# A change to a kernel

A Trainium2 kernel in raw Bass. Each change is traced through the code before it is run; then its result is given, and at the end why.

## The inputs

From the reference program:

~~~python
kernel_name = 'mk_gnn_preln_d4_gnn_r8_0139c0'
~~~

The reference program's inputs, by name, type and shape:

~~~text
x: float32 [12500, 64]
src: int32 [212500]
dst: int32 [212500]
edge_attr_16: float32 [212500, 16]
edge_attr_64: float32 [212500, 64]
L0_gnn_We_w: float32 [64, 64]
L0_gnn_We_b: float32 [64]
L0_gnn_eps: float32 [1, 1]
L0_gnn_W1: float32 [64, 128]
L0_gnn_b1: float32 [128]
L0_gnn_W2: float32 [128, 64]
L0_gnn_b2: float32 [64]
L1_gnn_W_m1: float32 [144, 64]
L1_gnn_b_m1: float32 [64]
L1_gnn_W_m2: float32 [64, 64]
L1_gnn_b_m2: float32 [64]
L1_gnn_W_u1: float32 [128, 64]
L1_gnn_b_u1: float32 [64]
L1_gnn_W_u2: float32 [64, 64]
L1_gnn_b_u2: float32 [64]
L1_gnn_gamma: float32 [64]
L1_gnn_beta: float32 [64]
L2_gnn_theta_w: float32 [64, 64]
L2_gnn_theta_b: float32 [64]
L2_gnn_phi_w: float32 [64, 64]
L2_gnn_phi_b: float32 [64]
L3_gnn_ws0: float32 [64, 128]
L3_gnn_wn0: float32 [64, 128]
L3_gnn_b0: float32 [128]
L3_gnn_ws1: float32 [128, 128]
L3_gnn_wn1: float32 [128, 128]
L3_gnn_b1: float32 [128]
L3_gnn_ws2: float32 [128, 64]
L3_gnn_wn2: float32 [128, 64]
L3_gnn_b2: float32 [64]
~~~

## The kernel

This version passes the check below. Parts that the changes do not touch are left out, as marked.

~~~python
import numpy as np
import concourse.bass as bass
from concourse import mybir
from contextlib import ExitStack
N = 12500
E = 212500
D = 64
H = 128
P = 128
LN_EPS = 1e-5
U = 16
HALF = U // 2
# ... lines 13 to 22 stand in the diff
ROWS = CHUNKS * P
COLS = ROWS + P
C7 = 7
NLOOP = CHUNKS // C7
# ... lines 27 to 32 stand in the diff
ALU = mybir.AluOpType
ACT = mybir.ActivationFunctionType
AX = mybir.AxisListType
PACK = dict(ident=(128, 128), iota=(128, 128), wet=(64, 128), w1=(64, 128), b1=(128, 1), w2=(128, 64), b2=(128, 64),
# ... lines 37 to 39 left out
            sb1=(128, 128), wn1=(128, 128), wns2=(128, 128), sb2=(128, 64), zero=(128, 1), index=(128, 1))
# ... lines 41 to 45 left out
def gnn(nc, x_in, src_in, dst_in, next_in, dstrow_in, prevrow_in, ea_in, ef_in, pack_in, out):
    ctx = ExitStack()
    with ctx:
        def sb(name, shape, dt=F32):
            return ctx.enter_context(nc.sbuf_tensor(name, shape, dt))
        def sem(name):
            return ctx.enter_context(nc.semaphore(name))
        widths = [D, D, D, D, H, D]
        table = [nc.dram_tensor(f"table{k}", (ROWS, w), F32).ap() for k, w in enumerate(widths)]
        table_nm = [t.rearrange("(p c) f -> p (c f)", p=P) for t in table]
# ... lines 56 to 62 left out
        agg = sb("agg", [P, COLS])
        big = sb("big", [P, COLS])
        x_nm = sb("x_nm", [P, CHUNKS * D])
        h_nm = sb("h_nm", [P, CHUNKS * D])
        src_idx = sb("src_idx", [P, NT + U], I32)
        base = sb("base", [1, NT + HALF], I32)
        rel = sb("rel", [P, NT + HALF], BF16)
        rel_end = sb("rel_end", [P, NT + HALF], BF16)
        deg = sb("deg", [P, CHUNKS])
        rdeg = sb("rdeg", [P, CHUNKS, 1])
        no_in = sb("no_in", [P, CHUNKS, 1])
        idxw = sb("idxw", [P, U], I32)
# ... lines 75 to 82 left out
        PS = ctx.enter_context(nc.psum_tensor("PS", [P, 8 * 512], F32))
        def w(name):
            r, c = PACK[name]
            return W[0:r, AT[name]:AT[name] + c]
        def carve(*sizes):
            at, got = 0, []
# ... lines 89 to 93 left out
        def bank(b, n=512, o=0, rows=P):
            return PS[0:rows, b * 512 + o:b * 512 + o + n]
        def n3(ap):
            return ap.rearrange("p (c f) -> p c f", c=C7)
        msg_f, rest, S_f = arena[:, 0:U * H], arena[:, U * D:AR - U * P], arena[:, AR - U * P:AR]
        S = S_f.rearrange("p (t w) -> p t w", t=U)
        gathered = [sem(f"gathered{j}") for j in range(U)]
        phase = sem("phase")
# ... lines 102 to 110 stand in the diff
            landed_before.append([n + FULL + (j < TAIL) for j, n in enumerate(landed_before[-1])])
        class Pass:
            def __init__(self, k, name, rows):
                self.k, self.rows, self.width = k, rows, widths[k]
# ... lines 115 to 120 stand in the diff
        PL0, PL1, PL2, PL3a, PL3b, PL3c = (Pass(k, n, r) for k, (n, r) in enumerate(
            [("l0", P), ("l1", D + 1), ("l2", D), ("l3a", D), ("l3b", H), ("l3c", D)]))
        rows_ready = [sem(f"row_s{h}") for h in range(2)]
        rows_summed = [sem(f"row_summed{h}") for h in range(2)]
        rows_added = [sem(f"row_added{h}") for h in range(2)]
        for ps, n in ((PL3a, "l3a"), (PL3b, "l3b"), (PL3c, "l3c")):
            ps.rows_landed = [sem(f"{n}_rows_landed{h}") for h in range(2)]
            ps.turns = (ps.k - 3) * QUADS
            ps.turns_s = (ps.k - 3) * (QUADS + 1)
        PL1.used = sem("l1_used")
# ... lines 131 to 136 stand in the diff
        row_at = {who: row_f[0:1, 4 * P + k * P:5 * P + k * P].bitcast(I32).rearrange("p (h r) -> p h r", h=2)
                  for k, who in enumerate(("sp", "act"))}
        rows_of = {"sp": range(0, QROWS), "act": range(QROWS, P)}
        row_engine = {"sp": mybir.EngineType.SP, "act": mybir.EngineType.Activation}
        row_idx_in = {who: [sem(f"{who}_row_idx_in{h}") for h in range(2)] for who in ("sp", "act")}
        def row_numbers_in(eng, who, n, h):
            r = rows_of[who]
            eng.dma_start(row_at[who][:, h, :], row_idx[bass.ds(n, 1), r[0]:r[-1] + 1]
                          ).then_inc(row_idx_in[who][h], 16)
        def row_loads(eng, ps, who, h, quarter):
            at = slice(quarter * 16, quarter * 16 + 16)
            _, rows = nc.values_load_multi_w_load_instructions(
# ... lines 149 to 153 left out
        def row_turn(eng, ps, who, q, h, between=None):
            eng.wait_ge(rows_summed[h], q + ps.turns + 1)
            eng.wait_ge(row_idx_in[who][h], q * 16 + (ps.k - 3) * (QUADS + 1) * 16 + 16)
# ... lines 157 to 163 left out
        def row_numbers_done(eng, ps, who):
            for h in range(2):
                eng.wait_ge(row_idx_in[who][h], (ps.k - 2) * (QUADS + 1) * 16)
# ... lines 167 to 182 left out
        def pool_gathers(pool, ps, used, unit):
            n, q = U // unit, 4 // unit
            with pool.Fori(0, NIT) as i:
                for g in range(4):
# ... lines 187 to 189 left out
                    hold(pool)
                    for j in range(4 * g, 4 * g + 4):
                        pool.indirect_dma_start(
                            out=ps.msg[:, j, :], out_offset=None, in_=table[ps.k],
# ... lines 194 to 200 stand in the diff
            idx_in(sp, ps, i + 1, half)
        def next_idx_summed(sp, ps, i, half):
            sp.wait_ge(ps.summed, i * U + half * HALF + HALF + U)
            hold(sp)
            idx_in(sp, ps, i + 1, half)
        def tile_landed(eng, ps, i, j):
            eng.wait_ge(gathered[j], i * 16 + (landed_before[ps.k][j] + 1) * 16)
        def half_landed(eng, ps, i, half):
            for j in range(half * HALF, (half + 1) * HALF):
                tile_landed(eng, ps, i, j)
        def dve_bases(columns):
            _, b = nc.values_load_multi_w_load_instructions(
                base[0:1, columns], engines=[mybir.EngineType.DVE], min_val=0, max_val=N,
# ... lines 214 to 222 stand in the diff
                dve.wait_ge(ps.summed, i * U + j + 1 + U)
                dve.wait_ge(ps.added, i * U + j + 4)
                win = agg[0:ps.rows, bass.ds(b[first + j], P)]
                dve.tensor_tensor(out=win, in0=acc_slot(j, ps.rows), in1=win, op=ALU.add).then_inc(ps.added, 1)
# ... lines 227 to 246 left out
        out_stored = sem("out_stored")
# ... lines 248 to 259 left out
        win = big[:, 0:U * D].rearrange("p (t f) -> p t f", t=U)
# ... lines 261 to 270 left out
        class Stage:
            def __init__(self, name, on=None, turns=NLOOP, **steps):
                self.steps = {who: names.split() for who, names in steps.items()}
                on = on or {}
                self.sem = {who: on[who].sem[who] if who in on else sem(f"{name}_{who}") for who in steps}
                self.base = {who: on[who].end[who] if who in on else 0 for who in steps}
                self.end = {who: self.base[who] + (turns + 1) * len(names) for who, names in self.steps.items()}
                self.told = {who: 0 for who in steps}
            def start(self, eng, who):
                if who in self.sem:
                    eng.sem_inc(self.sem[who], len(self.steps[who]))
            def done(self, ins, who, name):
                names = self.steps[who]
                assert names[self.told[who] % len(names)] == name, (who, name)
                self.told[who] += 1
                ins.then_inc(self.sem[who], 1)
            def after(self, eng, i, *whos):
                for what in whos:
                    who, name = what.rstrip("<").split(".")
                    k = len(self.steps[who])
                    ahead = 0 if what.endswith("<") else k
                    eng.wait_ge(self.sem[who], i * k + self.base[who] + ahead + self.steps[who].index(name) + 1)
        def skewed(eng, who, stages, body, count=NLOOP):
            n = len(stages)
            for stage in stages:
                stage.start(eng, who)
            for k in range(n - 1):
                body(k, *(k - j >= 0 for j in range(n)))
            with eng.Fori(n - 1, count) as k:
                body(k, *[True] * n)
            for k in range(count, count + n - 1):
                body(k, *(k - j < count for j in range(n)))
            barrier(eng, who)
        NORM = "{0}sum {0}centred {0}sumsq {0}var {0}rstd {0}normed"
        AX0 = Stage("ax0", turns=NLOOP // 2, dve=NORM.format("") + " tab", act="squared std")
        AX1 = Stage("ax1", turns=NLOOP // 2, dve=NORM.format("") + " tab", act="squared std", sp="stored")
        AY = Stage("ay", turns=NLOOP // 2, pe="HT0 HT1", act="hT0 hT1")
        B0 = Stage("b0", pe="Z", act="zT", pool="zero xb", on=dict(pe=AY, act=AX0))
        B1 = Stage("b1", pe="O", dve="x", on=dict(dve=AX0))
        BY = Stage("by", act="squared std", dve=NORM.format(""), pool="even odd", on=dict(act=AX1, dve=AX1))
        BT = Stage("bt", pe="HT TAB", act="hT hT2 tab", sp="stored", on=dict(act=AY))
        C0 = Stage("c0", pe="H1T RU", act="hc hc2 agT h1T h1T2 rT rT2", pool="zero hb", on=dict(pe=B0, act=B0, pool=B0))
        C1 = Stage("c1", pe="O", act="vsquared vstd", dve="v0 v " + NORM.format("v"), pool="scaled shifted x",
                   on=dict(pe=B1, act=BY, dve=B1, pool=BY))
        CY = Stage("cy", act="squared std", dve="sum centred sumsq var rstd normed2 normed", on=dict(act=BT, dve=BY))
        CT = Stage("ct", pe="HT THPH", act="hT hT2", on=dict(pe=BT))
        CU = Stage("cu", act="tab", dve="diff", sp="stored")
        D0 = Stage("d0", act="aggc", pool="zero", on=dict(act=C0, pool=C0))
# ... lines 319 to 334 stand in the diff
        tb2 = tb2_f.rearrange("p (h c f) -> p h c f", h=2, c=C7)
# ... lines 336 to 343 stand in the diff
        def ncol(i):
            return bass.ds(i * NC, NC)
        NA = C7 // 2 * P + P
        NB = NC - NA
# ... lines 348 to 352 left out
        def half_of(c):
            return (0, c) if c < NA // P else (D, c - NA // P)
        in_pairs = (0, 4, 1, 5, 2, 6, 3)
        def halves():
# ... lines 357 to 362 stand in the diff
            sp.dma_start(W[:, :], pack_in).then_inc(s_load_x, 16)
            sp.dma_start(x_nm[:, :], x_in).then_inc(s_load_x, 16)
            sp.dma_start(src_idx[:, 0:NT], src_in).then_inc(s_load, 16)
            sp.dma_start(base[:, 0:NT], dst_in[0:1, :]).then_inc(s_load, 16)
            for k, a in enumerate((dst_in, next_in, dstrow_in, prevrow_in, dst_in[0:1, :].to_broadcast([P, NT]))):
                sp.dma_start(big[:, k * NT:(k + 1) * NT].bitcast(I32), a).then_inc(s_load, 16)
            barrier(sp, "sp")
            def store_loop(lp, what, src, dst, n, count=NLOOP):
                with sp.Fori(0, count) as i:
                    lp.after(sp, i, what)
# ... lines 373 to 379 stand in the diff
            barrier(sp, "sp")
            def attributes_in(i, h):
                sp.wait_ge(PL0.summed, i * U + (h + 1) * HALF)
                sp.dma_start(ea_f[:, h * HALF * D:(h + 1) * HALF * D],
                             ea_in[bass.ds((i * 2 + h) * P, P), :]).then_inc(ea_in_sem[h], 16)
                sp.dma_start(ef[0:16, h, :], ef_in[:, bass.ds((i * 2 + h) * HALF * P, HALF * P)]
                             ).then_inc(ef_in_sem[h], 16)
            def terms_out(i, h):
                sp.wait_ge(ew_sb, i * 2 + h + 3)
                sp.dma_start(ew_dram[bass.ds((i * 2 + h) * P, P), :], ews[:, h, :]).then_inc(ew_stored, 16)
                sp.wait_ge(ew_stored, i * 32 + h * 16 + 16)
                sp.sem_inc(ew_free, 1)
# ... lines 392 to 403 left out
            sp.dma_start(dst_dram[ROWS:ROWS + P, :], agg[:, ROWS:ROWS + D]).then_inc(s_mask, 16)
# ... lines 405 to 415 left out
            def first_idx(ps):
                idx_in(sp, ps, 0, 0)
                idx_in(sp, ps, 0, 1)
# ... lines 419 to 424 left out
                sp.sem_inc(BT.sem["sp"], 1)
# ... lines 426 to 450 left out
            sp.dma_start(deg_dram[0:1, :], agg[D:D + 1, 0:ROWS]).then_inc(s_load, 16)
# ... lines 452 to 456 left out
            def mask_in(i, h):
                sp.wait_ge(scanned, i * 4 + h * 2 + 2)
                sp.dma_start(mask[:, h, :], mask_dram[0:1, bass.ds((i * 2 + h) * HALF * P, HALF * P)]
                             .to_broadcast([D, HALF * P])).then_inc(mask_in_sem[h], 16)
# ... lines 461 to 470 left out
            def idx_pass(ps):
                row_numbers_in(sp, "sp", 0, 0)
                row_numbers_in(sp, "sp", 1, 1)
                with sp.Fori(0, QUADS) as q:
                    for h in range(2):
# ... lines 476 to 494 stand in the diff
        def _(pool):
            pool.memset(src_idx[:, NT:NT + U], 0).then_inc(s_zero, 1)
            pool.memset(base[:, NT:NT + HALF], 0).then_inc(s_zero, 1)
            pool.memset(rel[:, NT:NT + HALF], 0.0).then_inc(s_zero, 1)
            pool.memset(rel_end[:, NT:NT + HALF], 0.0).then_inc(s_zero, 1)
            pool.wait_ge(s_zero, 4)
            pool.memset(agg[D:P, :], 0.0).then_inc(s_zero, 1)
# ... lines 502 to 516 stand in the diff
                stage.done(ins, "pool", name)
                stage.after(pool, i, "pool." + name)
            def spread_row(name):
                return w(name).rearrange("p (c f) -> p c f", c=1).to_broadcast([P, C7, D])
# ... lines 521 to 524 left out
                    on_pool(B0, k, "zero", pool.tensor_copy(agg[:, ncol(k)], w("zero").to_broadcast([P, NC])))
# ... lines 526 to 540 left out
                    C0.done(pool.tensor_copy(agg[0:D, ncol(k)], w("zero")[0:D].to_broadcast([D, NC])), "pool", "zero")
# ... lines 542 to 555 left out
            def loop_d(k, x, v, y, t):
                if v:
                    on_pool(D1, k - 1, "clear", pool.tensor_copy(kept, w("zero").to_broadcast([P, NF])))
                if x:
                    D0.after(pool, k, "act.aggc")
                    on_pool(D0, k, "zero", pool.tensor_copy(agg[0:D, ncol(k)], w("zero")[0:D].to_broadcast([D, NC])))
                if v:
                    D1.after(pool, k - 1, "dve.kept")
# ... lines 564 to 576 stand in the diff
            def copy(lp, i, name, dst, src, *waits, func=ACT.Copy, **kw):
                lp.after(act, i, *waits)
                lp.done(act.activation(dst, src, func, **kw), "act", name)
# ... lines 580 to 599 left out
            act.sem_inc(ew_sb, 2)
# ... lines 601 to 686 left out
            def back_copy(i, g):
                act.wait_ge(back_t, i * 4 + g + 3)
                act.wait_ge(PL2.summed, i * U + 4 * g + 12)
                act.activation(back[:, g % 2, :], bank(4 + g % 2, 4 * D), ACT.Copy).then_inc(back_sb, 1)
            act.sem_inc(back_sb, 2)
# ... lines 692 to 709 left out
            def row_pass(ps):
                row_numbers_in(act, "act", 0, 0)
                row_numbers_in(act, "act", 1, 1)
                with act.Fori(0, QUADS) as q:
# ... lines 714 to 754 stand in the diff
            count = [0]
            def setup(ins):
                count[0] += 1
                ins.then_inc(s_setup, 1)
                dve.wait_ge(s_setup, count[0])
            def chain(lp, i, name, ins):
                lp.done(ins, "dve", name)
                lp.after(dve, i, "dve." + name)
# ... lines 763 to 771 left out
            def norm_scale(lp, i, dst, pre="", relu=True, xc=xc, stat=stat):
# ... lines 773 to 775 left out
                if relu:
                    ins = dve.scalar_tensor_tensor(out=dst, in0=xc, scalar=0.0, in1=rstd.to_broadcast([P, C7, D]),
                                                   op0=ALU.max, op1=ALU.mult)
                else:
                    ins = dve.tensor_tensor(dst, xc, rstd.to_broadcast([P, C7, D]), ALU.mult)
                chain(lp, i, pre + "normed", ins)
            def bcast(name, n=D):
                return w(name).rearrange("p (c f) -> p c f", c=1).to_broadcast([P, C7, n])
# ... lines 784 to 799 left out
                    chain(lp, k, "tab", dve.tensor_tensor(a_tb[:, h], a_hs[:, h], bcast("we_b"), ALU.add))
            dve.wait_ge(s_load, 7 * 16)
            dst, nxt, dstrow, prevrow, base_b = (big[:, k * NT:(k + 1) * NT].bitcast(I32) for k in range(5))
            f0, f1 = big[:, 5 * NT:6 * NT], big[:, 6 * NT:7 * NT]
# ... lines 804 to 812 left out
            def sum_pass(ps):
                dve.sem_inc(ps.added, 4)
                setup(dve.tensor_copy(iota_ps, w("iota")))
                dve_s(dve, ps, 0, rel, range(HALF))
                with dve.Fori(0, NIT) as i:
                    b = dve_bases(bass.ds(i * U, U))
                    for j in range(U):
                        dve_add(dve, ps, b, i, [j])
                        dve_s(dve, ps, i, rel, [j + HALF])
# ... lines 822 to 834 stand in the diff
                                      scalar1=rel[:, bass.ds(q * 2 + ROW_AT + h, 1)],
                                      scalar2=None, op0=ALU.is_equal).then_inc(rows_ready[h], 1)
                def row_add(q, h, done):
                    b = dve_bases(bass.ds(q * 2 + ROW_AT + h, 1))
                    dve.wait_ge(rows_summed[h], q + ps.turns + 2)
                    dve.wait_ge(ps.added, done + 4)
                    win = agg[0:ps.rows, bass.ds(b[0], P)]
                    dve.tensor_tensor(out=win, in0=bank(4 + h, P, 0, ps.rows), in1=win, op=ALU.add
                                      ).then_inc(rows_added[h], 1)
                    row_s(q + 1, h)
                def row_is_in(q, h):
                    return lambda: dve.wait_ge(rows_added[h], q + ps.turns + 2)
# ... lines 847 to 854 left out
                dve.sem_inc(ps.added, 4)
                if ps is PL3a:
                    dve.sem_inc(rows_added[0], 1)
                    dve.sem_inc(rows_added[1], 1)
                setup(dve.tensor_copy(iota_ps, w("iota")))
                dve_s(dve, ps, 0, rel, range(HALF))
                row_s(0, 0)
                row_s(0, 1)
# ... lines 863 to 871 stand in the diff
            setup(dve.tensor_scalar(rel_end[:, 0:NT], rel_f, -1.0, None, ALU.add))
            setup(dve.tensor_tensor(m_f, dstrow, prevrow, ALU.is_equal))
            setup(dve.tensor_scalar(m_f, m_f, -0.5, 3.3895313892515355e38, ALU.add, ALU.mult))
            setup(dve.tensor_scalar(mask_f, m_f, 2.0, None, ALU.mult))
            by_row = dstrow.rearrange("q (c e) -> q c e", e=P)
            dve.tensor_tensor(relrow_f.rearrange("q (c e) -> q c e", e=P), by_row,
                              by_row[:, :, 0:1].to_broadcast([P, NT // P, P]), ALU.subtract).then_inc(s_mask, 1)
# ... lines 879 to 911 left out
            setup(dve.tensor_copy(iota_ps, w("iota")))
# ... lines 913 to 992 left out
            def loop_d(k, x, v, y, t):
# ... lines 994 to 1009 left out
                if y:
# ... lines 1011 to 1013 left out
                    norm_scale(DY, m, hs)
            skewed(dve, "dve", (D0, D1, DY, DT), loop_d)
            def mean_and_self(first, nextone, k):
# ... lines 1017 to 1053 stand in the diff
            def mm(out_, lhsT, rhs, start=True, stop=True):
                return pe.matmul(out_, lhsT, rhs, start=start, stop=stop)
            def transposes(dst_bank, src3, rows_in, cols_in):
                hold(pe)
                for c in range(C7):
                    last = pe.transpose(bank(dst_bank, rows_in, c * rows_in, cols_in), src3(c),
                                        w("ident")[0:rows_in, 0:rows_in])
                return last
# ... lines 1062 to 1069 left out
            def sum_tiles(ps, i, js, message, waits=None):
                for j in js:
                    if waits:
                        waits(j)
                    pe.wait_ge(ps.s_ready, i * U + j + 1)
                    pe.wait_ge(ps.added, i * U + j + 1)
                    mm(acc_slot(j, ps.rows), message(j), S[:, j, :]).then_inc(ps.summed, 1)
            pe.sem_inc(PL0.summed, U)
            pe.sem_inc(ew_free, 2)
            with pe.Fori(0, NIT) as i:
                for h in range(2):
                    pe.wait_ge(ef_in_sem[h], i * 16 + 16)
                    pe.wait_ge(ew_sb, i * 2 + h + 1)
                    for t in range(HALF):
                        last = mm(bank(4 + h, D, t * D), ef[0:17, h, t * P:(t + 1) * P], w("wc"))
# ... lines 1085 to 1208 left out
            def back_and_sums(i, g):
# ... lines 1210 to 1212 left out
                for j in range(4):
                    last = pe.transpose(bank(4 + g % 2, D, j * D), run[:, g % 2, j * P:(j + 1) * P],
# ... lines 1215 to 1229 left out
            def loop_d(k, x, v, y, t):
# ... lines 1231 to 1235 left out
                if v:
# ... lines 1237 to 1240 left out
                    for c in range(C7):
                        last = pe.transpose(bank(0, D, c * D), aggc[0:D, chunk(c)], w("ident")[0:D, 0:D])
                    D1.done(last, "pe", "T")
                if t:
                    DT.after(pe, r, "act.hT", "act.self<")
                    for c in range(C7):
                        last = mm(bank(4, H, c * H), hT[0:D + 1, chunk(c)], w("ws0"))
                    DT.done(last, "pe", "SELF")
            skewed(pe, "pe", (D0, D1, DY, DT), loop_d)
            def sage_pass(ps):
                def regular(i, js):
                    sum_tiles(ps, i, js, lambda j: ps.msg[:, j, :], waits=lambda j: tile_landed(pe, ps, i, j))
                def row_sum(q, h):
                    pe.wait_ge(ps.rows_landed[h], q * (P * 16) + P * 16)
                    pe.wait_ge(rows_ready[h], q + ps.turns_s + 1)
                    pe.wait_ge(rows_added[h], q + ps.turns + 1)
                    mm(bank(4 + h, P, 0, ps.rows), row_msg[:, h, 0:ps.width], row_S[:, h, :]
                       ).then_inc(rows_summed[h], 1)
                def quad(q, first):
                    regular(q * 4, range(U))
                    if not first:
                        row_sum(q - 1, 1)
                    regular(q * 4 + 1, range(U))
# ... lines 1264 to 1324 stand in the diff
           L1_gnn_W_u2, L1_gnn_b_u2, L1_gnn_gamma, L1_gnn_beta, L2_gnn_theta_w, L2_gnn_theta_b, L2_gnn_phi_w,
           L2_gnn_phi_b, L3_gnn_ws0, L3_gnn_wn0, L3_gnn_b0, L3_gnn_ws1, L3_gnn_wn1, L3_gnn_b1, L3_gnn_ws2,
           L3_gnn_wn2, L3_gnn_b2):
    import concourse.bacc as bacc
# ... lines 1329 to 1331 left out
    def tiles(v):
        return np.ascontiguousarray(v.reshape(NT, P).T)
    def rows(v):
# ... lines 1335 to 1347 left out
    parts = dict(
        ident=eye, iota=np.broadcast_to(np.arange(P, dtype=np.float32), (P, P)),
# ... lines 1350 to 1360 left out
        sb1=every(L3_gnn_b1, H), wn1=a(L3_gnn_wn1), wns2=np.concatenate([a(L3_gnn_wn2), a(L3_gnn_ws2)], axis=1),
        sb2=every(L3_gnn_b2, D), zero=np.zeros((P, 1), np.float32),
# ... lines 1363 to 1378 left out
~~~

## The check

Each version is built for the chip and then run in the instruction-level simulator with its race detector on. The run must end, and the outputs must be finite and agree with the reference within bounds. A version can fail by a data race, a semaphore race, a deadlock, NaN or inf, wrong values, a read of memory that it has not written, or a refusal by the build. The simulator fills memory that was never written with NaN and refuses most reads of bytes that still belong to an earlier tile.

## Change 1, to the kernel above

~~~diff
--- before.py
+++ after.py
@@ -13,10 +13,12 @@
 NT = -(-E // (P * U)) * U
 NIT = NT // U
 FULL = 100
-QUADS = FULL // 4
+QUADS = FULL // 4 - 1
 ROW_TILES = 2 * QUADS
 TAIL = -(-E // P) - FULL * U - ROW_TILES
-ROW_AT = FULL * U + TAIL
+ROW_AT = 0
+GATHERS = FULL * U + TAIL
+LATE = QUADS * 4 * U
 QROWS = P // 2
 assert 0 < TAIL < U
 CHUNKS = -(-N // P)
@@ -27,6 +29,11 @@
 NC = C7 * P
 NF = C7 * D
 assert C7 * NLOOP == CHUNKS
+def tiles_before(k, ahead=0):
+    return min(-(-(NC * (k + 1) + E - N) // P) - ahead, -(-E // P) - ahead)
+def slot_at(k):
+    return min(GATHERS, LATE + -(-(k * (GATHERS - LATE)) // (NLOOP - 1) // 4) * 4)
+assert all(slot_at(k) >= tiles_before(k, ROW_TILES) for k in range(NLOOP))
 F32 = mybir.dt.float32
 BF16 = mybir.dt.bfloat16
 I32 = mybir.dt.int32
@@ -102,9 +109,11 @@
         phases = dict(sp=0, act=0, pool=0, dve=0, pe=0)
         def hold(eng):
             eng.nop(nofuse=True)
-        def barrier(eng, who):
+        def arrive(eng, who):
             phases[who] += 1
             eng.drain().then_inc(phase, 1)
+        def barrier(eng, who):
+            arrive(eng, who)
             eng.wait_ge(phase, 5 * phases[who])
         landed_before = [[k * NIT for j in range(U)] for k in range(4)]
         for k in range(2):
@@ -115,6 +124,7 @@
                 self.msg = (msg_f[:, 0:U * self.width]).rearrange("p (t f) -> p t f", t=U)
                 self.idx_ready = [sem(f"{name}_idx_ready{h}") for h in range(2)]
                 self.s_ready = sem(f"{name}_s_ready")
+                self.first = ROW_TILES if k > 2 else 0
                 self.summed = sem(f"{name}_summed")
                 self.used = self.summed
                 self.added = sem(f"{name}_added")
@@ -131,6 +141,19 @@
         PL2.used = sem("l2_used")
         def acc_slot(T, rows):
             return bank((2, 3, 6, 7)[T % 4], P, 0, rows)
+        def late_slot(t, rows):
+            return bank(6 + t // 4 % 2, P, t % 4 * P, rows)
+        def late_slots(who, stages, eng, body, tiles, more):
+            for stage in stages:
+                stage.start(eng, who)
+            at = LATE
+            for k in range(NLOOP + more):
+                if k < NLOOP:
+                    tiles(at, slot_at(k))
+                    at = slot_at(k)
+                body(k)
+        def turn_of(k, late):
+            return k - late if 0 <= k - late < NLOOP else None
         row_f = arena[:, U * H:AR - U * P]
         row_msg = row_f[:, 0:2 * H].rearrange("p (h f) -> p h f", h=2)
         row_S = row_f[:, 2 * H:2 * H + 2 * P].rearrange("p (h w) -> p h w", h=2)
@@ -194,7 +217,7 @@
                             in_offset=bass.IndirectOffsetOnAxis(ap=idxw[:, j:j + 1], axis=0)
                         ).then_inc(gathered[j], 16)
         def idx_in(sp, ps, i, half):
-            sp.dma_start(idxw[:, half * HALF:(half + 1) * HALF], src_idx[:, bass.ds(i * U + half * HALF, HALF)]
+            sp.dma_start(idxw[:, half * HALF:(half + 1) * HALF], src_idx[:, bass.ds(i * U + ps.first + half * HALF, HALF)]
                          ).then_inc(ps.idx_ready[half], 16)
         def next_idx(sp, ps, i, half):
             half_landed(sp, ps, i, half)
@@ -214,9 +237,11 @@
                 skip_runtime_bounds_check_because="dst holds node numbers below N, the padding N")
             return b
         iota_ps = bank(0, P)
-        def dve_s(dve, ps, i, column, js):
+        def dve_s(dve, ps, i, column, js, numbers=None):
+            if numbers is None:
+                numbers = w("iota") if ps is PL2 else iota_ps
             for j in js:
-                dve.tensor_scalar(out=S[:, j % U, :], in0=w("iota") if ps is PL2 else iota_ps, scalar1=column[:, bass.ds(i * U + j, 1)],
+                dve.tensor_scalar(out=S[:, j % U, :], in0=numbers, scalar1=column[:, bass.ds(i * U + ps.first + j, 1)],
                                   scalar2=None, op0=ALU.is_equal).then_inc(ps.s_ready, 1)
         def dve_add(dve, ps, b, i, js, first=0):
             for j in js:
@@ -319,16 +344,14 @@
         D1 = Stage("d1", pe="T", dve="y keep kept", pool="clear x", on=dict(pe=C0, dve=C1, pool=C1))
         DY = Stage("dy", act="squared std", dve=NORM.format(""), sp="stored", on=dict(act=C1, dve=CY))
         DT = Stage("dt", pe="HT SELF", act="hT self", on=dict(pe=C1, act=CY))
-        E0 = Stage("e0", act="aggc", pool="zero", on=dict(act=D0, pool=D0))
-        E1 = Stage("e1", pe="M", dve="mean sum", on=dict(pe=D1, dve=D1))
+        E1 = Stage("e1", pe="M", dve="mean sum", act="zero", on=dict(pe=D1, dve=D1, act=D0))
         E2 = Stage("e2", pe="ZT", act="z", sp="stored", on=dict(pe=DT, act=DY))
         E3 = Stage("e3", pe="SELF", act="zT", dve="self", on=dict(pe=CT, act=CT, dve=CU))
-        F0 = Stage("f0", act="aggc", pool="zero", on=dict(act=E0, pool=E0))
-        F1 = Stage("f1", pe="M", dve="mean sum", on=dict(pe=E1, dve=E1))
+        F1 = Stage("f1", pe="M", dve="mean sum", act="zero", on=dict(pe=E1, dve=E1, act=E1))
         F2 = Stage("f2", pe="ZT", act="z", on=dict(pe=E2, act=E2))
         F3 = Stage("f3", pe="BOTH", act="zT", on=dict(pe=E3, act=E3))
         F4 = Stage("f4", act="tab", dve="self", sp="stored", on=dict(dve=E3))
-        GX = Stage("gx", pe="T", act="aggc", dve="mean sum x")
+        GX = Stage("gx", pe="T", dve="mean sum x")
         (hc_f, uT, zT, xc_f, sq_f, hs_f, hT, tb_f, v_f, r1) = carve(
             NF, NC, NC, NF, NF, NF, NC, NF, NF, NC)
         tb2_f = arena[:, AR - NC:AR]
@@ -336,8 +359,9 @@
         hc, xc, sq, hs, tb, vv = (n3(a) for a in (hc_f, xc_f, sq_f, hs_f, tb_f, v_f))
         a_xc, a_sq, a_hs, a_tb = (a.rearrange("p (h c f) -> p h c f", h=2, c=C7) for a in carve(*[2 * NF] * 4))
         a_tb_f = arena[:, 6 * NF:8 * NF]
-        aggc, z_f, zr_f, zT3, kept = uT, r1, zT, hT, zT[:, 0:NF]
-        zs_f = tb2_f
+        aggc, kept = uT, zT[:, 0:NF]
+        z_f, zs_f, zr_f, zT3 = (h_nm[:, k * NC:(k + 1) * NC] for k in range(4))
+        late_tb, late_v_f = n3(h_nm[:, 4 * NC:4 * NC + NF]), h_nm[:, 0:NF]
         zr = zr_f.rearrange("p (c f) -> p c f", c=C7)
         def nf(i):
             return bass.ds(i * NF, NF)
@@ -357,6 +381,7 @@
             return [(0, 512), (512, NC)]
         def chunk(c, n=P):
             return slice(c * n, (c + 1) * n)
+        s_tab = {lp: sem(f"rows_stored{n}") for n, lp in enumerate((AX1, BT, CU, DY, E2, F4))}
         block = ctx.enter_context(nc.Block())
         @block.sync
         def _(sp):
@@ -373,7 +398,6 @@
                     sp.dma_start(dst[:, bass.ds(i * n, n)], src).then_inc(s_tab[lp], 16)
                     sp.wait_ge(s_tab[lp], i * 16 + 16)
                     sp.sem_inc(lp.sem["sp"], 1)
-            s_tab = {lp: sem(f"rows_stored{n}") for n, lp in enumerate((AX1, BT, CU, DY, E2, F4))}
             for lp in s_tab:
                 lp.start(sp, "sp")
             store_loop(AX1, "dve.tab", a_tb_f, table_nm[0], 2 * NF, NLOOP // 2)
@@ -476,19 +500,41 @@
                         row_turn(sp, ps, "sp", q, h,
                                  lambda c: next_idx_summed(sp, ps, q * 4 + h * 2 + c // 2, c % 2))
                 row_numbers_done(sp, ps, "sp")
-                barrier(sp, "sp")
+            def late_idx(ps, then=None):
+                def tiles(frm, to):
+                    for t in range(frm, to):
+                        if t % HALF == HALF - 1 and t < FULL * U:
+                            next_idx_summed(sp, ps, t // U, t % U // HALF)
+                    if to == GATHERS and then:
+                        sp.wait_ge(ps.summed, GATHERS + U)
+                        first_idx(then)
+                return tiles
+            def store(stage, what, n, src, dst, width):
+                stage.after(sp, n, what)
+                sp.dma_start(dst[:, n * width:(n + 1) * width], src).then_inc(s_tab[stage], 16)
+                sp.wait_ge(s_tab[stage], n * 16 + 16)
+                sp.sem_inc(stage.sem["sp"], 1)
+            def slot_e(k):
+                n = turn_of(k, 3)
+                if n is not None:
+                    store(E2, "act.z", n, zr_f, table_nm[4], NC)
+            def slot_f(k):
+                n = turn_of(k, 5)
+                if n is not None:
+                    store(F4, "act.tab", n, late_tb, table_nm[5], NF)
+            def slot_g(k):
+                n = turn_of(k, 2)
+                if n is not None:
+                    GX.after(sp, n, "dve.x")
+                    sp.dma_start(out[:, n * NF:(n + 1) * NF], x_nm[:, n * NF:(n + 1) * NF]).then_inc(out_stored, 16)
             idx_pass(PL3a)
-            first_idx(PL3b)
-            store_loop(E2, "act.z", zr_f, table_nm[4], NC)
+            late_slots("sp", (), sp, slot_e, late_idx(PL3a, PL3b), 3)
             barrier(sp, "sp")
             idx_pass(PL3b)
-            first_idx(PL3c)
-            store_loop(F4, "act.tab", tb_f, table_nm[5], NF)
+            late_slots("sp", (), sp, slot_f, late_idx(PL3b, PL3c), 5)
             barrier(sp, "sp")
             idx_pass(PL3c)
-            with sp.Fori(0, NLOOP) as i:
-                GX.after(sp, i, "dve.x")
-                sp.dma_start(out[:, nf(i)], x_nm[:, nf(i)]).then_inc(out_stored, 16)
+            late_slots("sp", (), sp, slot_g, late_idx(PL3c), 2)
             sp.wait_ge(out_stored, 16 * NLOOP)
             barrier(sp, "sp")
         @block.gpsimd
@@ -502,15 +548,7 @@
             pool.memset(agg[0:D, ROWS:COLS], 0.0).then_inc(s_zero, 1)
             pool.wait_ge(s_zero, 6)
             barrier(pool, "pool")
-            def zeros(stage, i, *consumers):
-                stage.after(pool, i, *consumers)
-                stage.done(pool.tensor_copy(agg[:, ncol(i)], w("zero").to_broadcast([P, NC])), "pool", "zero")
             barrier(pool, "pool")
-            def zero_loop(stage, *consumers):
-                stage.start(pool, "pool")
-                with pool.Fori(0, NLOOP) as i:
-                    zeros(stage, i, *consumers)
-                barrier(pool, "pool")
             pool_gathers(pool, PL0, PL0.used, 1)
             barrier(pool, "pool")
             def on_pool(stage, i, name, ins):
@@ -564,13 +602,12 @@
                     on_pool(D1, k - 1, "x", pool.tensor_tensor(x_nm[:, nf(k - 1)], kept, x_nm[:, nf(k - 1)], ALU.add))
             skewed(pool, "pool", (D0, D1, DY, DT), loop_d)
             pool_gathers_rows(pool, PL3a)
-            barrier(pool, "pool")
-            zero_loop(E0, "act.aggc")
+            arrive(pool, "pool")
+            pool.wait_ge(s_tab[E2], 16 * NLOOP)
             pool_gathers_rows(pool, PL3b)
-            barrier(pool, "pool")
-            zero_loop(F0, "act.aggc")
+            arrive(pool, "pool")
+            pool.wait_ge(s_tab[F4], 16 * NLOOP)
             pool_gathers_rows(pool, PL3c)
-            barrier(pool, "pool")
             barrier(pool, "pool")
         @block.scalar
         def _(act):
@@ -714,41 +751,39 @@
                     for h in range(2):
                         row_turn(act, ps, "act", q, h)
                 row_numbers_done(act, ps, "act")
-                barrier(act, "act")
+            def no_tiles(frm, to):
+                pass
             skewed(act, "act", (D0, D1, DY, DT), loop_d)
             row_pass(PL3a)
-            def loop_e(k, e0, e1, e2, e3):
-                if e3:
-                    E2.after(act, k - 3, "pe.ZT")
-                    copy(E3, k - 3, "zT", zT3, bank(2, NC), "pe.SELF<")
-                if e2:
-                    E1.after(act, k - 2, "dve.sum")
-                    copy(E2, k - 2, "z", zr_f, zs_f, "pe.ZT<", "sp.stored<", func=ACT.Relu)
-                if e0:
-                    if e1:
-                        E1.after(act, k - 1, "pe.M")
-                    copy(E0, k, "aggc", aggc[0:D], agg[0:D, ncol(k)])
-            skewed(act, "act", (E0, E1, E2, E3), loop_e)
+            def cleared(stage, n):
+                copy(stage, n, "zero", agg[:, n * NC:(n + 1) * NC], w("zero").to_broadcast([P, NC]), "pe.M")
+            def slot_e(k):
+                if (n := turn_of(k, 3)) is not None:
+                    E2.after(act, n, "pe.ZT")
+                    copy(E3, n, "zT", zT3, bank(2, NC), "pe.SELF<")
+                if (n := turn_of(k, 2)) is not None:
+                    E1.after(act, n, "dve.sum")
+                    copy(E2, n, "z", zr_f, zs_f, "pe.ZT<", "sp.stored<", func=ACT.Relu)
+                if (n := turn_of(k, 1)) is not None:
+                    cleared(E1, n)
+            late_slots("act", (E1, E2, E3), act, slot_e, no_tiles, 3)
+            barrier(act, "act")
             row_pass(PL3b)
-            def loop_f(k, f0, f1, f2, f3, f4):
-                if f3:
-                    F2.after(act, k - 3, "pe.ZT")
-                    copy(F3, k - 3, "zT", zT3, bank(2, NC), "pe.BOTH<")
-                if f4:
-                    F3.after(act, k - 4, "pe.BOTH")
-                    copy(F4, k - 4, "tab", tb, n3(bank(4, NC))[:, :, 0:D], "sp.stored<")
-                if f2:
-                    F1.after(act, k - 2, "dve.sum")
-                    copy(F2, k - 2, "z", zr_f, zs_f, "pe.ZT<", func=ACT.Relu)
-                if f0:
-                    if f1:
-                        F1.after(act, k - 1, "pe.M")
-                    copy(F0, k, "aggc", aggc, agg[:, ncol(k)])
-            skewed(act, "act", (F0, F1, F2, F3, F4), loop_f)
+            def slot_f(k):
+                if (n := turn_of(k, 3)) is not None:
+                    F2.after(act, n, "pe.ZT")
+                    copy(F3, n, "zT", zT3, bank(2, NC), "pe.BOTH<")
+                if (n := turn_of(k, 4)) is not None:
+                    F3.after(act, n, "pe.BOTH")
+                    copy(F4, n, "tab", late_tb, n3(bank(4, NC))[:, :, 0:D], "sp.stored<")
+                if (n := turn_of(k, 2)) is not None:
+                    F1.after(act, n, "dve.sum")
+                    copy(F2, n, "z", zr_f, zs_f, "pe.ZT<", func=ACT.Relu)
+                if (n := turn_of(k, 1)) is not None:
+                    cleared(F1, n)
+            late_slots("act", (F1, F2, F3, F4), act, slot_f, no_tiles, 4)
+            barrier(act, "act")
             row_pass(PL3c)
-            GX.start(act, "act")
-            with act.Fori(0, NLOOP) as i:
-                copy(GX, i, "aggc", aggc[0:D], agg[0:D, ncol(i)], "pe.T<")
             barrier(act, "act")
         @block.vector
         def _(dve):
@@ -822,13 +857,12 @@
                 barrier(dve, "dve")
             def row_sums_pass(ps):
                 def regular(i, js, after_row=None):
-                    b = dve_bases(bass.ds(i * U, len(js)))
+                    b = dve_bases(bass.ds(i * U + ps.first, len(js)))
                     for j in js:
                         if j == 0 and after_row:
                             after_row()
                         dve_add(dve, ps, b, i, [j])
-                        if len(js) == U or j + HALF < TAIL:
-                            dve_s(dve, ps, i, rel, [j + HALF])
+                        dve_s(dve, ps, i, rel, [j + HALF])
                 def row_s(q, h):
                     dve.wait_ge(rows_summed[h], q + ps.turns + 1)
                     dve.tensor_scalar(out=row_S[:, h, :], in0=iota_ps,
@@ -863,9 +897,20 @@
                 quad(0, True)
                 with dve.Fori(1, QUADS) as q:
                     quad(q, False)
-                regular(FULL, range(TAIL))
-                row_add(QUADS - 1, 1, FULL * U + TAIL)
-                barrier(dve, "dve")
+                row_add(QUADS - 1, 1, LATE)
+            def late_adds(ps):
+                def tiles(frm, to):
+                    for t in range(frm, to):
+                        if t == frm or t % U == 0:
+                            n = min(U - t % U, to - t)
+                            b, t0 = dve_bases(slice(ps.first + t, ps.first + t + n)), t
+                        dve.wait_ge(ps.summed, min(t // 4 * 4 + 4, GATHERS) + U)
+                        dve.wait_ge(ps.added, t + 4)
+                        win = agg[0:ps.rows, bass.ds(b[t - t0], P)]
+                        dve.tensor_tensor(out=win, in0=late_slot(t, ps.rows), in1=win, op=ALU.add).then_inc(ps.added, 1)
+                        if t + HALF < GATHERS:
+                            dve_s(dve, ps, t // U, rel, [t % U + HALF], w("iota"))
+                return tiles
             dve.memset(ef_f[:, :], 1.0).then_inc(s_ones, 1)
             setup(dve.tensor_tensor(m_f, dst, nxt, ALU.not_equal))
             setup(dve.scalar_tensor_tensor(out=rel_f, in0=rel_f, scalar=1.0, in1=m_f, op0=ALU.add, op1=ALU.mult))
@@ -1017,37 +1062,40 @@
                 first.after(dve, k, "pe.M")
                 chain(first, k, "mean", dve.tensor_tensor(
                     z_f.rearrange("p (c f) -> p c f", c=C7), bank(0, NC).rearrange("p (c f) -> p c f", c=C7),
-                    rdeg[:, bass.ds(k * C7, C7), :].to_broadcast([P, C7, H]), ALU.mult))
+                    rdeg[:, k * C7:(k + 1) * C7, :].to_broadcast([P, C7, H]), ALU.mult))
                 nextone.after(dve, k, "act.z<")
                 chain(first, k, "sum", dve.tensor_tensor(zs_f, z_f, big[:, ncol(k)], ALU.add))
-            def loop_e(k, e0, e1, e2, e3):
-                if e1:
-                    mean_and_self(E1, E2, k - 1)
-                if e3:
-                    E3.after(dve, k - 3, "pe.SELF")
-                    chain(E3, k - 3, "self", dve.tensor_tensor(
-                        big[:, ncol(k - 3)].rearrange("p (c f) -> p c f", c=C7),
-                        bank(4, NC).rearrange("p (c f) -> p c f", c=C7), bcast("sb1", H), ALU.add))
-            def loop_f(k, f0, f1, f2, f3, f4):
-                if f4:
-                    F4.after(dve, k - 4, "act.tab")
-                    chain(F4, k - 4, "self", dve.tensor_tensor(
-                        n3(h_nm[:, nf(k - 4)]), n3(bank(4, NC))[:, :, D:2 * D], bcast("sb2"), ALU.add))
-                if f1:
-                    mean_and_self(F1, F2, k - 1)
+            def slot_e(k):
+                if (n := turn_of(k, 1)) is not None:
+                    mean_and_self(E1, E2, n)
+                if (n := turn_of(k, 3)) is not None:
+                    E3.after(dve, n, "pe.SELF")
+                    chain(E3, n, "self", dve.tensor_tensor(
+                        n3(big[:, ncol(n)]), n3(bank(4, NC)), bcast("sb1", H), ALU.add))
+            def slot_f(k):
+                if (n := turn_of(k, 4)) is not None:
+                    F4.after(dve, n, "act.tab")
+                    chain(F4, n, "self", dve.tensor_tensor(
+                        n3(big[:, nf(n)]), n3(bank(4, NC))[:, :, D:2 * D], bcast("sb2"), ALU.add))
+                if (n := turn_of(k, 1)) is not None:
+                    mean_and_self(F1, F2, n)
+            def slot_g(k):
+                if (n := turn_of(k, 1)) is not None:
+                    late_v = n3(late_v_f)
+                    GX.after(dve, n, "pe.T")
+                    chain(GX, n, "mean", dve.tensor_tensor(
+                        late_v, n3(bank(0, NF)), rdeg[:, n * C7:(n + 1) * C7, :].to_broadcast([P, C7, D]), ALU.mult))
+                    chain(GX, n, "sum", dve.tensor_tensor(late_v_f, late_v_f, big[:, nf(n)], ALU.add))
+                    chain(GX, n, "x", dve.scalar_tensor_tensor(out=x_nm[:, nf(n)], in0=late_v_f, scalar=0.0,
+                                                               in1=x_nm[:, nf(n)], op0=ALU.max, op1=ALU.add))
             row_sums_pass(PL3a)
-            skewed(dve, "dve", (E0, E1, E2, E3), loop_e)
+            late_slots("dve", (E1, E3), dve, slot_e, late_adds(PL3a), 3)
+            barrier(dve, "dve")
             row_sums_pass(PL3b)
-            skewed(dve, "dve", (F0, F1, F2, F3, F4), loop_f)
+            late_slots("dve", (F1, F4), dve, slot_f, late_adds(PL3b), 4)
+            barrier(dve, "dve")
             row_sums_pass(PL3c)
-            GX.start(dve, "dve")
-            with dve.Fori(0, NLOOP) as i:
-                GX.after(dve, i, "pe.T")
-                chain(GX, i, "mean", dve.tensor_tensor(
-                    vv, n3(bank(0, NF)), rdeg[:, bass.ds(i * C7, C7), :].to_broadcast([P, C7, D]), ALU.mult))
-                chain(GX, i, "sum", dve.tensor_tensor(v_f, v_f, h_nm[:, nf(i)], ALU.add))
-                chain(GX, i, "x", dve.scalar_tensor_tensor(out=x_nm[:, nf(i)], in0=v_f, scalar=0.0, in1=x_nm[:, nf(i)],
-                                                           op0=ALU.max, op1=ALU.add))
+            late_slots("dve", (GX,), dve, slot_g, late_adds(PL3c), 1)
             barrier(dve, "dve")
         @block.tensor
         def _(pe):
@@ -1264,61 +1312,80 @@
                     regular(q * 4 + 2, range(U))
                     row_sum(q, 0)
                     regular(q * 4 + 3, range(U))
-                pe.sem_inc(ps.summed, U)
                 if ps is PL3a:
+                    pe.sem_inc(ps.summed, U)
                     pe.sem_inc(rows_summed[0], 1)
                     pe.sem_inc(rows_summed[1], 1)
                 quad(0, True)
                 with pe.Fori(1, QUADS) as q:
                     quad(q, False)
-                regular(FULL, range(TAIL))
                 row_sum(QUADS - 1, 1)
-                barrier(pe, "pe")
+            def late_sums(ps, then=None):
+                def tiles(frm, to):
+                    for t in range(frm, to):
+                        tile_landed(pe, ps, t // U, t % U)
+                        pe.wait_ge(ps.s_ready, t + 1)
+                        if t % 4 == 0:
+                            pe.wait_ge(ps.added, t + 4 if t == LATE else t)
+                        mm(late_slot(t, ps.rows), ps.msg[:, t % U, :], S[:, t % U, :]).then_inc(ps.summed, 1)
+                    if to == GATHERS and frm < to and then:
+                        pe.wait_ge(ps.summed, GATHERS + U)
+                        pe.sem_inc(then.summed, U)
+                return tiles
+            def all_added(ps, n):
+                pe.wait_ge(ps.added, tiles_before(n, ROW_TILES) + 4)
+                if n == 0:
+                    for h in range(2):
+                        pe.wait_ge(rows_added[h], ps.turns + QUADS + 1)
+                        pe.wait_ge(rows_ready[h], ps.turns_s + QUADS + 1)
+                    pe.wait_ge(ps.s_ready, LATE + HALF)
+                hold(pe)
+            def product(dst_bank, lhsT, weight):
+                for c in range(C7):
+                    last = mm(bank(dst_bank, H, c * H), lhsT[:, chunk(c)], w(weight))
+                return last
+            def slot_e(k):
+                if (n := turn_of(k, 0)) is not None:
+                    all_added(PL3a, n)
+                    E1.after(pe, n, "dve.mean<")
+                    E1.done(product(0, agg[0:D, n * NC:(n + 1) * NC], "wn0"), "pe", "M")
+                if (n := turn_of(k, 3)) is not None:
+                    E3.after(pe, n, "act.zT", "dve.self<")
+                    E3.done(product(4, zT3, "ws1"), "pe", "SELF")
+                if (n := turn_of(k, 2)) is not None:
+                    E2.after(pe, n, "act.z")
+                    E3.after(pe, n, "act.zT<")
+                    E2.done(transposes(2, lambda c: zr[:, c, :], P, H), "pe", "ZT")
+            def slot_f(k):
+                if (n := turn_of(k, 0)) is not None:
+                    all_added(PL3b, n)
+                    F1.after(pe, n, "dve.mean<")
+                    F1.done(product(0, agg[:, n * NC:(n + 1) * NC], "wn1"), "pe", "M")
+                if (n := turn_of(k, 3)) is not None:
+                    F3.after(pe, n, "act.zT")
+                    F4.after(pe, n, "act.tab<", "dve.self<")
+                    F3.done(product(4, zT3, "wns2"), "pe", "BOTH")
+                if (n := turn_of(k, 2)) is not None:
+                    F2.after(pe, n, "act.z")
+                    F3.after(pe, n, "act.zT<")
+                    F2.done(transposes(2, lambda c: zr[:, c, :], P, H), "pe", "ZT")
+            def slot_g(k):
+                if (n := turn_of(k, 0)) is not None:
+                    all_added(PL3c, n)
+                    GX.after(pe, n, "dve.mean<")
+                    hold(pe)
+                    for c in range(C7):
+                        last = pe.transpose(bank(0, D, c * D), agg[0:D, n * NC + c * P:n * NC + (c + 1) * P],
+                                            w("ident")[0:D, 0:D])
+                    GX.done(last, "pe", "T")
             sage_pass(PL3a)
-            def loop_e(k, e0, e1, e2, e3):
-                if e1:
-                    E0.after(pe, k - 1, "act.aggc")
-                    E1.after(pe, k - 1, "dve.mean<")
-                    for c in range(C7):
-                        last = mm(bank(0, H, c * H), aggc[0:D, chunk(c)], w("wn0"))
-                    E1.done(last, "pe", "M")
-                if e3:
-                    E3.after(pe, k - 3, "act.zT", "dve.self<")
-                    for c in range(C7):
-                        last = mm(bank(4, H, c * H), zT3[:, chunk(c)], w("ws1"))
-                    E3.done(last, "pe", "SELF")
-                if e2:
-                    E2.after(pe, k - 2, "act.z")
-                    E3.after(pe, k - 2, "act.zT<")
-                    E2.done(transposes(2, lambda c: zr[:, c, :], P, H), "pe", "ZT")
-            skewed(pe, "pe", (E0, E1, E2, E3), loop_e)
+            late_slots("pe", (E1, E2, E3), pe, slot_e, late_sums(PL3a, PL3b), 3)
+            barrier(pe, "pe")
             sage_pass(PL3b)
-            def loop_f(k, f0, f1, f2, f3):
-                if f1:
-                    F0.after(pe, k - 1, "act.aggc")
-                    F1.after(pe, k - 1, "dve.mean<")
-                    for c in range(C7):
-                        last = mm(bank(0, H, c * H), aggc[:, chunk(c)], w("wn1"))
-                    F1.done(last, "pe", "M")
-                if f3:
-                    F3.after(pe, k - 3, "act.zT")
-                    F4.after(pe, k - 3, "act.tab<", "dve.self<")
-                    for c in range(C7):
-                        last = mm(bank(4, H, c * H), zT3[:, chunk(c)], w("wns2"))
-                    F3.done(last, "pe", "BOTH")
-                if f2:
-                    F2.after(pe, k - 2, "act.z")
-                    F3.after(pe, k - 2, "act.zT<")
-                    F2.done(transposes(2, lambda c: zr[:, c, :], P, H), "pe", "ZT")
-            skewed(pe, "pe", (F0, F1, F2, F3), loop_f)
+            late_slots("pe", (F1, F2, F3), pe, slot_f, late_sums(PL3b, PL3c), 3)
+            barrier(pe, "pe")
             sage_pass(PL3c)
-            GX.start(pe, "pe")
-            with pe.Fori(0, NLOOP) as i:
-                GX.after(pe, i, "act.aggc", "dve.mean<")
-                hold(pe)
-                for c in range(C7):
-                    last = pe.transpose(bank(0, D, c * D), aggc[0:D, chunk(c)], w("ident")[0:D, 0:D])
-                GX.done(last, "pe", "T")
+            late_slots("pe", (GX,), pe, slot_g, late_sums(PL3c), 0)
             barrier(pe, "pe")
 def kernel(x, src, dst, edge_attr_16, edge_attr_64, L0_gnn_We_w, L0_gnn_We_b, L0_gnn_eps, L0_gnn_W1, L0_gnn_b1,
            L0_gnn_W2, L0_gnn_b2, L1_gnn_W_m1, L1_gnn_b_m1, L1_gnn_W_m2, L1_gnn_b_m2, L1_gnn_W_u1, L1_gnn_b_u1,
~~~

### Trace

1. Hunks, in order.
 - Constants: QUADS 25→24, ROW_AT→0; GATHERS and LATE are new.
 - `tiles_before`, `slot_at` and an assert are added.
 - `barrier` splits off `arrive`.
 - `ps.first` shifts the index, rel and base columns of the three last passes.
 - `late_slot` uses banks 6/7; `late_slots` and `turn_of` are added.
 - `dve_s` takes `numbers`.
 - Stages E0/F0 go; E1/F1 gain act `zero`; GX loses `aggc`.
 - z_f, zs_f, zr_f, zT3, late_tb and late_v_f move to h_nm.
 - `s_tab` is created earlier.
 - SP, Act, DVE and PE replace the E/F/G loops by unrolled slots interleaved with the last tiles; Pool waits on `s_tab`.

2. Numbers. ceil(E/P)=1661, NT=1664, ROW_TILES=48, TAIL=1661-1600-48=13, GATHERS=1613, LATE=1536, CHUNKS=98, NLOOP=14, NC=896, NF=448. `slot_at`: 0→1536, 1→1544, 10→1596, 11→1604, 12→1608, 13→1613. `tiles_before(k,48)`: 1522, 1529, …, 1592, 1599, 1606, 1613. The assert holds at each of these.

3. Column ranges. Indices: i=100, half=1 reads src_idx 1656..1663. Bases: at most column 1660. rel: `t + HALF < GATHERS` limits the column to 48+1612=1660. Windows end at 12500+128=12628, within COLS=12672. Row tiles use columns 0..47; the spare `row_s(24,h)` reads 48 and 49. All lie inside.

4. Index loads. `idx_pass` covers i=0..95 and so loads idx 1..96; the late part fires at t%8==7 with t<1600, so i=96..99 loads idx 97..100. With `first_idx` that is 101 loads per half, matching 100 full rounds and a tail of 13. `landed_before` grows by `FULL + (j < TAIL)`, and PE's `tile_landed(t//U, t%U)` reaches i=100, j=12. The body of `pool_gathers_rows` and the making of `row_idx` are left out.

5. S and its counts. DVE makes 8 tiles first, then one per regular tile: 1544 = `LATE + HALF`. In the late part t=1536..1604 adds 69, for 1613. Slot (t+8)%16 was read by tile t-8; DVE has already waited `summed` past group t. Closed.

6. Does a late matmul write a bank that DVE is reading? At t=LATE the wait is `added >= t+4`, so all regular adds are finished. At later group starts it is `added >= t`, meaning tiles through t-5 are added, which is the last group in that bank. DVE reads only after `min(t//4*4+4, GATHERS) + U`, the whole group. Slot boundaries are multiples of four except 1613, which the `min` covers. Each matmul is start=True with no accumulation, so clearing the bank's written bits loses no data.

7. Is iota_ps (bank 0) overwritten by M(0) while still read? `all_added(…,0)` waits `s_ready >= LATE+HALF` and `rows_ready >= turns_s+25`; each h gives 1+24 increments a pass and turns_s steps by 25. Late S uses `w("iota")`. Banks 4/5 of the row sums: `rows_added >= turns+25`, which is 1+24 in the first pass. Banks 2/3: ZT comes first at k=2, after t=LATE's wait in slot 1. These three lines keep the banks apart.

8. Slot buffers. M waits `dve.mean<`; ZT waits `act.zT<`; SELF waits `dve.self<`; BOTH waits `act.tab<` and `dve.self<`. DVE's F4 self waits `act.tab`, so the two readers of banks 4/5 take turns. zs_f is guarded by `act.z<`, zr_f by `pe.ZT<` and, in E, `sp.stored<`; zT3 by SELF< or BOTH<. late_tb has `stored<`. h_nm use ends at 4·896+448=4032 of 6272. Is h_nm still needed there? The old F4 overwrote it with no printed read between, so nothing printed depends on its old contents.

9. F4's self now writes big[:, nf(n)]. At k, n=k-4 ends at 448(k-3), while F1 reads from 896(k-1) on; the lower part was read in earlier turns by the same engine through `chain`. G reads big[:, nf(n)] after the barrier.

10. agg. PE reads slice n after `tiles_before(n)` adds; Act clears it after `pe.M`, on all 128 partitions, and the next pass adds only after a barrier. Could a late add touch a slice being read or cleared? The bound assumes sorted edges with at least one edge left per later node, in total. At about 17 edges a node, late tiles (edge tiles 1584 on) start near column 11900, in slice 13, whose M(13) waits for all 1613. The input generator is not printed, but the margin is wide. The last row_add is near column 350, far from the late windows, and M(0) waits for it.

11. Barriers. After loop D: SP, Act, DVE and PE each have three; Pool has arrive, arrive, barrier. Pool's second arrival needs PL3b sums, which PE makes only past the first barrier, so no arrival can stand in for another engine's.

12. Pool without the barrier. It waits `s_tab[E2] >= 224`, all 14 stores landed, before gathering table 4. msg slots: PE gives `then.summed` U only after `summed >= GATHERS+U`. idxw: SP's `first_idx(then)` follows the same count, which implies all gathers landed. Slot temporaries are in h_nm, outside msg_f. The removed waits are replaced.

13. Deadlock? In slot k of E, SP stores n=k-3, needing Act's z at its slot k-1, then DVE's sum and PE's M earlier. PE body k needs the DVE adds of slot k, which follow DVE body k-1: mean(k-2), and self(k-4) from PE body k-1; its M(k) also needs mean(k-1), first in DVE body k, which needs M(k-1) of PE body k-1. That body needs zT(k-4) and z(k-3) from Act slot k-1, which needs stored(k-4) from SP slot k-1. SP's tiles there need only PE tiles of slot k-1. Every edge goes to an earlier slot, or earlier within the same one. For F, Act's tab(k-4) waits stored(k-5), SP slot k, whose own need is tab(k-5), Act slot k-1. The chain descends. Extra slots: E 3 everywhere; F 5/4/4/3; G 2/1/0; each covers turn 13.

14. Stage starts. PE, Act and DVE start exactly the stages holding their steps; SP still starts E2 and F4 through `s_tab`. E1 act rests on D0's end, F1 on E1's. Names told in `done` match the step orders. Removed pool steps have no remaining `after`.

15. Operand legality. `product` has K=64 rows of agg with wn0 or 128 with wn1; outputs are 128 columns within one bank. Act's clear reads an SBUF [P,1] broadcast and writes SBUF. DVE adds take one PSUM and one SBUF input, as the skill's one-PSUM-input rule asks.

16. Weighing: no fault is found. The riskiest new access is Act's clear and PE's direct read of agg beside DVE's late adds, closed by `pe.wait_ge(ps.added, tiles_before(n, ROW_TILES) + 4)` and "pe.M". The remaining risk sits in left-out lines using ROW_AT. The forecast is a pass.

Verdict before the run: it passes the check (chance of passing: 77 in 100).

### Result

The version passed the check. It also gave the right result on a Trainium2 chip.

## Why change 1 passed

A near version failed with a data race:

~~~text
PsumBankConflict: PSUM bank conflict (core 0): PE WRITE(PS) and the earlier DVE READ(PS) both use PSUM bank 0, partitions 0-31, and nothing orders them: the earlier instruction is DVE instruction #15008 and engine PE is only synchronized with DVE instructions through #15007.
[cut]
~~~

From that version to this one:

~~~diff
--- before.py
+++ after.py
@@ -1338,4 +1338,5 @@
                     for h in range(2):
                         pe.wait_ge(rows_added[h], ps.turns + QUADS + 1)
+                        pe.wait_ge(rows_ready[h], ps.turns_s + QUADS + 1)
                     pe.wait_ge(ps.s_ready, LATE + HALF)
                 hold(pe)
~~~

The sensitive place is PSUM bank 0. It holds `iota_ps`, which DVE reads to build S and `row_S`, and it is also the first bank that `product(0, …, "wn0")` writes. The old kernel had `barrier(dve, "dve")` and `barrier(pe, "pe")` between the two; the change removes both.

DVE's `row_add` increments `rows_added` on its add and only then calls `row_s(q + 1, h)`, which reads `iota_ps` once more and signals `rows_ready`. So `rows_added` cannot cover that last read. `s_ready` cannot either: the count awaited, `LATE + HALF`, is reached by `dve_s` calls that come before that last read.

The line that closes it is `pe.wait_ge(rows_ready[h], ps.turns_s + QUADS + 1)`. Each `h` gets 1 + 24 = 25 increments a pass, and `turns_s` steps by 25, so the wait includes the spare `row_s(24, h)`.

Without it, the near version stopped on a PE write against DVE instruction #15008 on bank 0, with PE synchronized only through #15007. Likely #15007 is the last `row_add` and #15008 the `row_s` after it; the message does not name them. The rule that decides is in the message and the PSUM skill page alike: two engines' accesses to one bank and quadrant must be ordered.

The trace in hindsight. Step 7 decided the case: it asked whether bank 0 is overwritten while `iota_ps` is still read, and closed it with `rows_ready >= turns_s+25`, counted 1+24. That is exactly the line the near version lacks. Step 16 ranked another place as riskiest, the clear of `agg` beside the late adds; the pass leaves that ordering standing too.

Recounted and right: `GATHERS` 1613, `LATE` 1536, 1544 + 69 = 1613 S tiles, `slot_at(12)` 1608 against `tiles_before(12, 48)` 1606, 224 for 14 stores.

Step 10 rested on an unprinted input generator, step 4 on the left-out gather body. The result settles both for the tested inputs, along with the deadlock question of step 13.

To carry over. When a barrier between a pass and the next PSUM writer is replaced by semaphore waits, list every read and write of that bank and check, for the last one of each other engine, that some awaited count is incremented by it, by a later compute instruction or drain of its engine, or by another engine that has waited for one of these. A semaphore raised by the instruction just before that access does not cover it.
